# A change to a kernel

A Trainium2 kernel in raw Bass. Each change is traced through the code before it is run; then its result is given, and at the end why.

## The inputs

The reference program's inputs, by name, type and shape:

~~~text
x: float32 [50000, 96]
src: int32 [25000]
dst: int32 [25000]
edge_attr_32: float32 [25000, 32]
edge_attr_96: float32 [25000, 96]
L0_gnn_mW1: float32 [128, 96]
L0_gnn_mb1: float32 [96]
L0_gnn_mW2: float32 [96, 96]
L0_gnn_mb2: float32 [96]
L0_gnn_gW1: float32 [128, 96]
L0_gnn_gb1: float32 [96]
L0_gnn_gW2: float32 [96, 1]
L0_gnn_gb2: float32 [1]
L0_gnn_uW1: float32 [192, 96]
L0_gnn_ub1: float32 [96]
L0_gnn_uW2: float32 [96, 96]
L0_gnn_ub2: float32 [96]
L0_gnn_ln_g: float32 [96]
L0_gnn_ln_b: float32 [96]
L1_gnn_Wq: float32 [96, 96]
L1_gnn_bq: float32 [96]
L1_gnn_Wk: float32 [96, 96]
L1_gnn_bk: float32 [96]
L1_gnn_We: float32 [96, 96]
L1_gnn_be: float32 [96]
L1_gnn_Wv: float32 [96, 96]
L1_gnn_bv: float32 [96]
~~~

## The kernel

This version passes the check below. Parts that the changes do not touch are left out, as marked.

~~~python
from contextlib import ExitStack
import numpy as np
import concourse.bass as bass
from concourse import mybir
P = 128
N, E, D, DE = 50000, 25000, 96, 32
HEADS = 8
HD = D // HEADS
DH = D + HEADS
EJ = 4
EROWS = P * EJ
EGROUPS = -(-E // EROWS)
EFULL = EGROUPS - 1
ETAIL_P = (E - EFULL * EROWS) // EJ
NJ = 8
NROWS = P * NJ
NGROUPS = -(-N // NROWS)
ZJ = 10
ZSTEPS = -(-N // (P * ZJ))
XSLOTS = 4
FIRST = 6
FAR = 1 << 20
BANK = 512
MAGIC = 0x5F3759DF
EPS = 1e-5
F32 = mybir.dt.float32
I32 = mybir.dt.int32
ALU = mybir.AluOpType
ACT = mybir.ActivationFunctionType
assert E % EJ == 0 and EGROUPS == NGROUPS
def sweep(eng, start, stop, front, back, step, slots=2):
    first, last = start + front, stop - back
    last -= (last - first) % slots
    for i in range(start, first):
        step(i, i % slots, False)
    with eng.Fori(first, last - slots + 1, slots) as i:
        for n in range(slots):
            step(i + n if n else i, (first + n) % slots, True)
    for i in range(last, stop):
        step(i, i % slots, False)
def per_slot(i, slot):
    return i * 8 + (16 - 8 * slot)
def per_slot4(i, slot):
    return i * 4 + (16 - 4 * slot)
def build(nc, x, src, dst, ea32, ea96, mW1, mb1, mW2, mb2, gW1, gb1, gW2, gb2, uW1, ub1, uW2, ub2,
          ln_g, ln_b, Wq, bq, Wk, bk, We, be, Wv, bv, ident_c, heads_c, spare_c, bounds_c, out):
    with ExitStack() as ctx:
        def sb(name, shape, dt=F32):
            return ctx.enter_context(nc.sbuf_tensor(name, shape, dt))
        def sem(name):
            return ctx.enter_context(nc.semaphore(name))
        agg_d = nc.dram_tensor("agg_d", [ZSTEPS * P * ZJ, D], F32).ap()
        x1_d = agg_d[0:N, :]
        cont_d = nc.dram_tensor("cont_d", [1, EGROUPS * EROWS + EJ], F32).ap()
        ident = sb("ident", [P, P])
        heads = sb("heads", [D, DH])
        mW1s, gW1s = sb("mW1s", [P, D]), sb("gW1s", [P, D])
        mW2s, gW2c, gW2s = sb("mW2s", [D + 1, D]), sb("gW2c", [D, 1]), sb("gW2s", [D, D])
        uW1x, uW1a, uW2s = sb("uW1x", [D, D]), sb("uW1a", [D, D]), sb("uW2s", [D + 1, D])
# ... lines 60 to 63 left out
        bqs, bks, bes, bvs = sb("bqs", [D, 1]), sb("bks", [D, 1]), sb("bes", [D, 1]), sb("bvs", [DH, 1])
        lng, lnb = sb("lng", [P, D]), sb("lnb", [P, D])
        zeros = sb("zeros", [P, ZJ * D])
        src_i, dst_i, next_i = (sb(n, [P, EGROUPS, EJ], I32) for n in ("src_i", "dst_i", "next_i"))
        group_dst = sb("group_dst", [1, EGROUPS + 1], I32)
        bounds = sb("bounds", [1, 2, NGROUPS], I32)
        counts = sb("counts", [1, 2, EGROUPS])
        pairs = sb("pairs", [1, 2, 2, EGROUPS], I32)
        need = sb("need", [1, 2, 2, EGROUPS], I32)
        need_agg, need_x1 = need[:, :, 0, :], need[:, :, 1, :]
        same = sb("same", [P, EGROUPS, EJ])
        put_at = sb("put_at", [P, EGROUPS, EJ], I32)
        dst_at = sb("dst_at", [P, EGROUPS, EJ], I32)
        rows = sb("rows", [P, EGROUPS * EJ, D])
        BELOW_GROUPS = -(-EGROUPS * NGROUPS // (EJ * D))
        below = (rows[0:1, (EGROUPS - BELOW_GROUPS) * EJ:, :].rearrange("a r f -> a (r f)")[:, 0:EGROUPS * NGROUPS]
                 .rearrange("a (e n) -> a e n", e=EGROUPS))
        x_in = sb("x_in", [P, XSLOTS, NJ * D])
        agg_in = sb("agg_in", [P, 2, NJ * D])
        nT = sb("nT", [D + 1, 2, NJ * P])
        hg, xb, y = (sb(n, [P, 2, NJ * D]) for n in ("hg", "xb", "y"))
        x1o, oo = sb("x1o", [P, 2, NJ * D]), sb("oo", [P, 2, NJ * D])
        bn = sb("bn", [P, 2, NJ, 6])
# ... lines 87 to 89 left out
        ein = sb("ein", [P, XSLOTS, EJ, D + DE])
# ... lines 91 to 96 left out
        seg = sb("seg", [DH, 2, EROWS])
        x1s, fin = (x_in[:, :, k * EJ * D:(k + 1) * EJ * D].rearrange("p s (j f) -> p s j f", j=EJ) for k in range(2))
        x1d = sb("x1d", [P, 2, EJ, D])
        ea = sb("ea", [P, 2, EJ, D])
# ... lines 101 to 109 left out
        ps = ctx.enter_context(nc.psum_tensor("ps", [P, 8, BANK], F32))
        def two_banks(b):
            return ps[:, b:b + 2, 0:EJ * D]
# ... lines 113 to 115 left out
        pads_set = sem("pads_set")
        edge_weights_loaded = sem("edge_weights_loaded")
        weights_loaded, index_loaded = sem("weights_loaded"), sem("index_loaded")
        first_loaded, src_loaded = sem("first_loaded"), sem("src_loaded")
        centre_step = sem("centre_step")
        index_made, same_made, cont_stored = sem("index_made"), sem("same_made"), sem("cont_stored")
        needs_step, needs_made = sem("needs_step"), sem("needs_made")
        weights_made, zeros_stored = sem("weights_made"), sem("zeros_stored")
        xs_gathered = [[sem(f"xs_gathered{t}_{j}") for j in range(EJ)] for t in range(2)]
        ein_loaded = [sem(f"ein_loaded{s}") for s in range(XSLOTS)]
        ein_turned, einT_copied = sem("ein_turned"), sem("einT_copied")
# ... lines 127 to 146 left out
        ea_loaded = [sem("ea_loaded0"), sem("ea_loaded1")]
        cmask_loaded = [sem("cmask_loaded0"), sem("cmask_loaded1")]
        ops_turned, opsT_copied = sem("ops_turned"), sem("opsT_copied")
# ... lines 150 to 154 left out
        cstats_step, croot_step, cnorm_ready = sem("cstats_step"), sem("croot_step"), sem("cnorm_ready")
        fin_made = sem("fin_made")
        out_scattered = [[sem(f"out_scattered{t}_{j}") for j in range(EJ)] for t in range(2)]
        edge_weights = [(ident[:], ident_c), (mW1s[:], mW1), (gW1s[:], gW1), (mW2s[0:D, :], mW2), (gW2c[:], gW2), (uW1a[:], uW1[D:2 * D, :])]
        edge_biases = [(mb1s, mb1), (gb1s, gb1)]
        weights = [(heads, heads_c), (uW1x, uW1[0:D, :]), (Wqs, Wq), (Wks, Wk), (Wes, We)]
        biases = [(ub1s, ub1), (bqs, bq), (bks, bk), (bes, be)]
        EDGE_WEIGHTS = 16 * (len(edge_weights) + len(edge_biases) + 2)
        WEIGHTS = 16 * (len(weights) + len(biases) + 6)
        def slot_total(slot):
            return 16 * len(range(slot, NGROUPS, 2))
        def node_rows(t, g):
            at = min(g * NROWS, N - NROWS) if isinstance(g, int) else g * NROWS
            return t[bass.DynSlice(at, NROWS), :].rearrange("(p j) f -> p (j f)", j=NJ)
        block = ctx.enter_context(nc.Block())
        @block.sync
        def _(sp):
            for a, b, landed in ((0, FIRST, first_loaded), (FIRST, EFULL, src_loaded)):
                sp.dma_start(src_i[:, a:b, :], src[a * EROWS:b * EROWS].rearrange("(g p j) -> p g j", p=P, j=EJ)).then_inc(landed, 16)
            sp.wait_ge(pads_set, 6)
            sp.dma_start(src_i[0:ETAIL_P, EFULL, :], src[EFULL * EROWS:E].rearrange("(p j) -> p j", j=EJ)).then_inc(src_loaded, 16)
            sp.dma_start(dst_i[:, 0:EFULL, :], dst[0:EFULL * EROWS].rearrange("(g p j) -> p g j", p=P, j=EJ)).then_inc(index_loaded, 16)
            sp.dma_start(dst_i[0:ETAIL_P, EFULL, :], dst[EFULL * EROWS:E].rearrange("(p j) -> p j", j=EJ)).then_inc(index_loaded, 16)
            sp.dma_start(next_i[:, 0:EFULL, :], dst[1:EFULL * EROWS + 1].rearrange("(g p j) -> p g j", p=P, j=EJ)).then_inc(index_loaded, 16)
            sp.dma_start(next_i[0:ETAIL_P - 1, EFULL, :], dst[EFULL * EROWS + 1:E - EJ + 1].rearrange("(p j) -> p j", j=EJ)).then_inc(index_loaded, 16)
            sp.dma_start(bounds[:], bounds_c).then_inc(index_loaded, 16)
            sp.dma_start(next_i[ETAIL_P - 1:ETAIL_P, EFULL, 0:EJ - 1], dst[E - EJ + 1:E].rearrange("(a j) -> a j", a=1)).then_inc(index_loaded, 16)
            def edge_step(i, q, inner, zeroing=False):
                s, t = q % 2, (q + 2) % XSLOTS
                if inner or i + 2 < EGROUPS:
                    if inner or i >= 2:
                        sp.wait_ge(ein_turned, i - 1)
                    for j in range(EJ):
                        sp.wait_ge(xs_gathered[s][j], per_slot(i + 2, s))
                    sp.dma_start(ein[:, t, :, 0:D], rows[:, bass.DynSlice(i * EJ + 2 * EJ, EJ), :]).then_inc(ein_loaded[t], 16)
                    if isinstance(i, int) and i + 2 == EFULL:
                        sp.dma_start(ein[0:ETAIL_P, t, :, D:D + DE], ea32[EFULL * EROWS:E, :].rearrange("(p j) f -> p j f", j=EJ)).then_inc(ein_loaded[t], 16)
                    else:
                        sp.dma_start(ein[:, t, :, D:D + DE], ea32[bass.DynSlice(i * EROWS + 2 * EROWS, EROWS), :].rearrange("(p j) f -> p j f", j=EJ)).then_inc(ein_loaded[t], 16)
                if not inner and i == -2:
                    sp.wait_ge(same_made, 1)
                    sp.dma_start(cont_d[:, 0:1], zeros[0:1, 0:1]).then_inc(cont_stored, 16)
                    sp.dma_start(cont_d[:, 1:1 + EGROUPS * EROWS].rearrange("a (g p j) -> (a p) g j", p=P, j=EJ), same[:]).then_inc(cont_stored, 16)
                if inner or -1 <= i < EGROUPS - 1:
                    sp.wait_ge(cont_stored, 32)
                    if inner or i >= 1:
                        sp.wait_ge(scanned, i)
                    sp.dma_start(mask[0:D, 1 - s, :], cont_d[:, bass.DynSlice(i * EROWS + EROWS, EROWS)].broadcast_to([D, EROWS])).then_inc(mask_loaded[1 - s], 16)
                if zeroing:
                    sp.dma_start(agg_d[bass.DynSlice(i * P * ZJ + 2 * P * ZJ, P * ZJ), :].rearrange("(p j) f -> p (j f)", j=ZJ), zeros[:]).then_inc(zeros_stored, 16)
            sweep(sp, -2, ZSTEPS - 2, 4, 0, lambda i, q, inner: edge_step(i, q, inner, True), XSLOTS)
            sweep(sp, ZSTEPS - 2, EGROUPS - 1, 0, 2, edge_step, XSLOTS)
            sp.wait_ge(needs_made, 1)
            def update_step(i, q, inner):
                s = q % 2
                if inner or 0 <= i + 3 < NGROUPS:
                    if inner or i >= 1:
                        sp.wait_ge(xb_made, i)
                    sp.dma_start(x_in[:, (q + 3) % XSLOTS, :], node_rows(x, i + 3)).then_inc(x_loaded[(q + 3) % XSLOTS], 16)
                if inner or 0 <= i + 2 < NGROUPS:
                    if inner or i >= 0:
# ... lines 216 to 234 left out
            def attend_step(i, s, inner):
                if inner or i + 1 < EGROUPS:
                    if inner or i >= 1:
                        sp.wait_ge(ops_turned, i * 3)
                    for j in range(EJ):
                        sp.wait_ge(xd_gathered[1 - s][j], per_slot(i + 1, 1 - s))
                    sp.dma_start(x1d[:, 1 - s, :, :], rows[:, bass.DynSlice(i * EJ + EJ, EJ), :]).then_inc(x1d_loaded[1 - s], 16)
                    if isinstance(i, int) and i + 1 == EFULL:
                        sp.dma_start(ea[0:ETAIL_P, 1 - s, :, :], ea96[EFULL * EROWS:E, :].rearrange("(p j) f -> p j f", j=EJ)).then_inc(ea_loaded[1 - s], 16)
                    else:
                        sp.dma_start(ea[:, 1 - s, :, :], ea96[bass.DynSlice(i * EROWS + EROWS, EROWS), :].rearrange("(p j) f -> p j f", j=EJ)).then_inc(ea_loaded[1 - s], 16)
                if inner or i + 1 < EGROUPS:
                    sp.wait_ge(cont_stored, 32)
                    if inner or i >= 1:
                        sp.wait_ge(cscanned, i)
                    sp.dma_start(mask[:, 1 - s, :], cont_d[:, bass.DynSlice(i * EROWS + EROWS, EROWS)].broadcast_to([DH, EROWS])).then_inc(cmask_loaded[1 - s], 16)
            sweep(sp, -1, EGROUPS - 1, 3, 1, attend_step)
            for j in range(EJ):
# ... lines 253 to 255 left out
        def _(pool):
            def rows_at(index, g, j):
                return bass.IndirectOffsetOnAxis(ap=index[:, g, j:j + 1], axis=0)
            pool.wait_ge(first_loaded, 16)
            for g in range(EGROUPS):
                if g == FIRST:
                    pool.wait_ge(src_loaded, 32)
                if g == EGROUPS - BELOW_GROUPS:
                    pool.wait_ge(needs_step, 6)
                for j in range(EJ):
                    if g >= 2:
                        pool.wait_ge(xs_gathered[g % 2][j], per_slot(g - 2, g % 2))
                    pool.indirect_dma_start(rows[:, g * EJ + j, :], None, x, rows_at(src_i, g, j)).then_inc(xs_gathered[g % 2][j], 16)
            pool.wait_ge(index_made, 2)
            pool.wait_ge(zeros_stored, 16 * ZSTEPS)
            for g in range(EGROUPS):
                pool.wait_ge(agg_copied, g + 1)
                for j in range(EJ):
                    if g >= 2:
                        pool.wait_ge(agg_added[g % 2][j], per_slot(g - 2, g % 2))
                    pool.indirect_dma_start(agg_d, rows_at(put_at, g, j), rows[:, g * EJ + j, :], None,
                                            bounds_check=N - 1, oob_is_err=False).then_inc(agg_added[g % 2][j], 16)
            pool.wait_ge(needs_made, 1)
            for g in range(EGROUPS):
                needs = [pool.value_load(need_x1[0:1, s, g:g + 1], min_val=16, max_val=slot_total(0)) for s in range(2)]
                for j in range(EJ):
                    if g < 2:
                        pool.wait_ge(agg_added[g % 2][j], slot_total(g % 2))
                    else:
                        pool.wait_ge(xd_gathered[g % 2][j], per_slot(g - 2, g % 2))
                for s in range(2):
                    pool.wait_ge(x1_stored[s], needs[s])
                for j in range(EJ):
                    pool.indirect_dma_start(rows[:, g * EJ + j, :], None, x1_d, rows_at(dst_at, g, j)).then_inc(xd_gathered[g % 2][j], 16)
            for s in range(2):
                pool.wait_ge(x1_stored[s], slot_total(s))
            LAG = 8
            for g in range(EGROUPS + LAG):
                if g < EGROUPS:
                    if g >= XSLOTS:
                        pool.wait_ge(ops_turned, 3 * (g - XSLOTS + 1))
                    for j in range(EJ):
                        if g >= 2:
                            pool.wait_ge(x1s_gathered[g % 2][j], per_slot(g - 2, g % 2))
                        pool.indirect_dma_start(x1s[:, g % XSLOTS, j, :], None, x1_d, rows_at(src_i, g, j)).then_inc(x1s_gathered[g % 2][j], 16)
                b = g - LAG
                if b == 0:
                    for s in range(2):
                        pool.wait_ge(out_stored[s], slot_total(s))
                if b >= 0:
                    pool.wait_ge(fin_made, b + 1)
                    for j in range(EJ):
                        if b >= 2:
                            pool.wait_ge(out_scattered[b % 2][j], per_slot(b - 2, b % 2))
                        pool.indirect_dma_start(out, rows_at(put_at, b, j), fin[:, b % XSLOTS, j, :], None,
                                                bounds_check=N - 1, oob_is_err=False).then_inc(out_scattered[b % 2][j], 16)
        @block.tensor
        def _(pe):
            pe.wait_ge(edge_weights_loaded, EDGE_WEIGHTS)
            pe.wait_ge(weights_made, 4)
            def turn(to, of, last=None):
                mmx = pe.transpose(to, of, ident[:, :])
                if last is not None:
                    mmx.then_inc(last, 1)
            def edge_step(i, q, inner):
                s, t = q % 2, (q + 1) % XSLOTS
                if inner or 0 <= i < EGROUPS:
                    pe.wait_ge(einT_copied, i + 1)
                    if inner or i >= 1:
                        pe.wait_ge(gelu_done, i * 2)
                    pe.matmul(ps[0:D, 2, :], mW1s[:, :], einT[:, s, :], start=True, stop=True).then_inc(hidden_summed, 1)
                    pe.matmul(ps[0:D, 3, :], gW1s[:, :], einT[:, s, :], start=True, stop=True).then_inc(hidden_summed, 1)
                if inner or i + 1 < EGROUPS:
                    pe.wait_ge(ein_loaded[t], (i + 1) * 8 + (32 - 8 * t))
                    if inner or i >= 1:
                        pe.wait_ge(einT_copied, i)
                    to = ps[:, 1 - s, :].rearrange("p (c j) -> p j c", j=EJ)
                    for j in range(EJ):
                        turn(to[:, j, :], ein[:, t, j, :], ein_turned if j == EJ - 1 else None)
                if inner or 0 <= i < EGROUPS:
                    pe.wait_ge(gelu_done, i * 2 + 1)
                    if inner or i >= 1:
                        pe.wait_ge(scanned, i)
                    pe.matmul(ps[0:D, 4, :], mW2s[:, :], gm1[:, :], start=True, stop=True).then_inc(message_summed, 1)
                    pe.wait_ge(gelu_done, i * 2 + 2)
                    if inner or i >= 1:
                        pe.wait_ge(tanh_done, i)
                    pe.matmul(ps[0:D, 5, :], gW2s[:, :], gg[:, :], start=True, stop=True).then_inc(gate_summed, 1)
                if inner or i >= 1:
                    pe.wait_ge(scanned, i)
                    if inner or i >= 3:
                        pe.wait_ge(agg_copied, i - 2)
                    of = seg[0:D, 1 - s, :].rearrange("p (c j) -> p j c", j=EJ)
                    for j in range(EJ):
                        m = pe.matmul(ps[:, 6 + (1 - s), j * D:(j + 1) * D], of[:, j, :], uW1a[:, :], start=True, stop=True)
                    m.then_inc(agg_summed, 1)
            sweep(pe, -1, EGROUPS + 1, 4, 2, edge_step, XSLOTS)
            pe.wait_ge(weights_loaded, WEIGHTS)
            pe.wait_ge(weights_made, 7)
            pe.wait_ge(einT_copied, EGROUPS)
            pe.wait_ge(gelu_done, 2 * EGROUPS)
# ... lines 357 to 394 left out
            def attend_step(i, q, inner):
                s = q % 2
                if inner or 0 <= i < EGROUPS:
# ... lines 398 to 402 left out
                    if inner or i >= 1:
                        pe.wait_ge(kq_made, i)
                    pe.matmul(ps[0:D, 4, :], Wqs[:, :], xdT, start=True, stop=True).then_inc(q_summed, 1)
                    if inner or i >= 1:
                        pe.wait_ge(clipped, i)
                    pe.matmul(ps[0:D, 5, :], Wes[:, :], eaT, start=True, stop=True).then_inc(e_summed, 1)
                    if inner or i >= 1:
                        pe.wait_ge(cscanned, i)
                    pe.matmul(ps[0:DH, 6, :], Wvs[:, :], xsT, start=True, stop=True).then_inc(v_summed, 1)
                if inner or i >= 1:
                    pe.wait_ge(cscanned, i)
                    if inner or i >= 2:
                        pe.wait_ge(yc_made, i - 1)
                    of = seg[:, 1 - s, :].rearrange("p (c j) -> p j c", j=EJ)
                    for j in range(EJ):
                        m = pe.transpose(ps[:, 7, j * DH:(j + 1) * DH], of[:, j, :], ident[0:DH, 0:DH])
                    m.then_inc(seg_turned, 1)
                if inner or i + 1 < EGROUPS:
                    for j in range(EJ):
                        pe.wait_ge(x1s_gathered[1 - s][j], per_slot(i + 1, 1 - s))
                    pe.wait_ge(x1d_loaded[1 - s], per_slot(i + 1, 1 - s))
                    pe.wait_ge(ea_loaded[1 - s], per_slot(i + 1, 1 - s))
                    if inner or i >= 0:
                        pe.wait_ge(opsT_copied, i * 3 + 3)
                    for b, (of, t) in enumerate(((x1s, (q + 1) % XSLOTS), (x1d, 1 - s), (ea, 1 - s))):
                        to = ps[0:D, b, :].rearrange("p (c j) -> p j c", j=EJ)
                        for j in range(EJ):
                            turn(to[:, j, :], of[:, t, j, :], ops_turned if j == EJ - 1 else None)
                if inner or 0 <= i < EGROUPS:
                    pe.wait_ge(kqe_made, i + 1)
                    pe.matmul(ps[0:DH, 5, :], heads[:, :], kqe[:, :], start=True, stop=True).then_inc(heads_summed, 1)
            sweep(pe, -1, EGROUPS + 1, 4, 2, attend_step, XSLOTS)
        @block.scalar
        def _(act):
            column = lambda t: t.rearrange("(d a) -> d a", a=1)
            row = lambda t: t.rearrange("(a d) -> a d", a=1)
            for to, of in edge_weights:
                act.dma_start(to, of).then_inc(edge_weights_loaded, 16)
            for to, of in edge_biases:
                act.dma_start(to[:], column(of)).then_inc(edge_weights_loaded, 16)
            act.dma_start(mW2s[D:D + 1, :], row(mb2)).then_inc(edge_weights_loaded, 16)
            act.dma_start(gb2s[:], column(gb2).broadcast_to([D, 1])).then_inc(edge_weights_loaded, 16)
            for to, of in weights:
                act.dma_start(to[:], of).then_inc(weights_loaded, 16)
            for to, of in biases:
                act.dma_start(to[:], column(of)).then_inc(weights_loaded, 16)
            act.dma_start(uW2s[0:D, :], uW2).then_inc(weights_loaded, 16)
            act.dma_start(uW2s[D:D + 1, :], row(ub2)).then_inc(weights_loaded, 16)
            for to, of in ((lng, ln_g), (lnb, ln_b)):
                act.dma_start(to[:], row(of).broadcast_to([P, D])).then_inc(weights_loaded, 16)
            act.wait_ge(pads_set, 6)
            act.dma_start(Wvs[:, 0:D], Wv).then_inc(weights_loaded, 16)
# ... lines 455 to 457 left out
            def edge_step(i, s, inner):
                if inner or i >= 0:
                    act.wait_ge(hidden_summed, i * 2 + 1)
                    if inner or i >= 1:
                        act.wait_ge(message_summed, i)
                    act.activation(gm[:, :], ps[0:D, 2, :], ACT.Gelu, bias=mb1s[:, 0:1]).then_inc(gelu_done, 1)
                    act.wait_ge(hidden_summed, i * 2 + 2)
                    if inner or i >= 1:
                        act.wait_ge(gate_summed, i)
                    act.activation(gg[:, :], ps[0:D, 3, :], ACT.Gelu, bias=gb1s[:, 0:1]).then_inc(gelu_done, 1)
                if inner or i + 1 < EGROUPS:
                    act.wait_ge(ein_turned, i + 2)
                    if inner or i >= 1:
                        act.wait_ge(hidden_summed, i * 2)
                    act.activation(einT[:, 1 - s, :], ps[:, 1 - s, :], ACT.Copy).then_inc(einT_copied, 1)
                if inner or i >= 0:
                    act.wait_ge(gate_summed, i + 1)
                    if inner or i >= 1:
                        act.wait_ge(gated, i)
                    act.activation(gate[:, :], ps[0:D, 5, :], ACT.Tanh, bias=gb2s[:, 0:1], scale=0.5).then_inc(tanh_done, 1)
# ... lines 478 to 496 left out
                def output(a, b):
                    if inner or i >= 5:
                        for j in range(a, b):
                            o = act.activation(oo[:, 1 - s, j * D:(j + 1) * D], x1o[:, 1 - s, j * D:(j + 1) * D], ACT.Identity,
                                               scale=nscale[:, k, 2, j:j + 1])
                        if b == NJ:
                            o.then_inc(out_made, 1)
# ... lines 504 to 544 left out
            sweep(act, -1, EGROUPS + 3, 8, 4, attend_step, XSLOTS)
        @block.vector
        def _(dve):
            dve.memset(src_i[:, EFULL, :], 0).then_inc(pads_set, 1)
            dve.memset(dst_i[:, EFULL, :], FAR).then_inc(pads_set, 1)
            dve.memset(next_i[:, EFULL, :], FAR).then_inc(pads_set, 1)
            dve.memset(zeros[:, :], 0.0).then_inc(pads_set, 1)
            dve.memset(Wvs[:, :], 0.0).then_inc(pads_set, 1)
            dve.memset(bvs[:, :], 1.0).then_inc(pads_set, 1)
            dve.memset(nT[D:D + 1, :, :], 1.0).then_inc(weights_made, 1)
            dve.memset(hidden[0][D:D + 1, :], 1.0).then_inc(weights_made, 1)
            dve.wait_ge(index_loaded, 16 * 6)
            dve.tensor_tensor(same[:, :, :], dst_i[:, :, :], next_i[:, :, :], ALU.is_equal).then_inc(same_made, 1)
            dve.tensor_scalar(dst_at[:, :, :], dst_i[:, :, :], N - 1, None, ALU.min).then_inc(index_made, 1)
            dve.wait_ge(same_made, 1)
            dve.scalar_tensor_tensor(put_at[:, :, :], same[:, :, :], float(FAR), dst_i[:, :, :], ALU.mult, ALU.add).then_inc(index_made, 1)
            dve.wait_ge(pads_set, 6)
            dve.wait_ge(edge_weights_loaded, EDGE_WEIGHTS)
            dve.tensor_scalar(gW2s[:, :], zeros[0:D, 0:D], gW2c[:, 0:1], None, ALU.add).then_inc(weights_made, 1)
            dve.tensor_scalar(mW2s[:, :], mW2s[:, :], 0.5, None, ALU.mult).then_inc(weights_made, 1)
            dve.tensor_scalar(gb2s[:, :], gb2s[:, :], 0.5, None, ALU.mult).then_inc(weights_made, 1)
            wide = [1, EGROUPS, NGROUPS]
            def centre_update():
                dve.wait_ge(weights_loaded, WEIGHTS)
                dve.tensor_scalar(centre[:, :], ident[0:D, 0:D], -1.0 / D, None, ALU.add).then_inc(weights_made, 1)
                dve.tensor_reduce(uW2m[:, 0:1], uW2s[:, :], mybir.AxisListType.X, ALU.add).then_inc(centre_step, 1)
                dve.wait_ge(centre_step, 1)
                dve.tensor_scalar(uW2m[:, 1:2], uW2m[:, 0:1], 1.0 / D, None, ALU.mult).then_inc(centre_step, 1)
                dve.wait_ge(centre_step, 2)
                dve.tensor_scalar(uW2s[:, :], uW2s[:, :], uW2m[:, 1:2], None, ALU.subtract).then_inc(weights_made, 1)
            def needs(part):
                if part == 0:
                    dve.memset(group_dst[:, EGROUPS:], FAR).then_inc(needs_step, 1)
                    dve.tensor_copy(group_dst[:, 0:EGROUPS], dst_i[0:1, :, 0]).then_inc(needs_step, 1)
                    dve.wait_ge(needs_step, 2)
                    dve.tensor_tensor(below[:, :, :], group_dst[:, 0:EGROUPS].unsqueeze(1).broadcast_to(wide),
                                      bounds[:, 0, :].unsqueeze(2).broadcast_to(wide), ALU.is_lt).then_inc(needs_step, 1)
                if part == 2:
                    dve.wait_ge(needs_step, 4)
                    dve.tensor_tensor(below[:, :, :], bounds[:, 1, :].unsqueeze(1).broadcast_to(wide),
                                      group_dst[:, 1:].unsqueeze(2).broadcast_to(wide), ALU.is_le).then_inc(needs_step, 1)
                if part in (1, 3):
                    dve.wait_ge(needs_step, 2 + part)
                    dve.tensor_reduce(counts[:, part // 2, :], below[:, :, :], mybir.AxisListType.X, ALU.add).then_inc(needs_step, 1)
                if part == 3:
                    dve.wait_ge(needs_step, 6)
                    dve.tensor_scalar(pairs[:, 0, :, :], counts[:, :, :], 2.0, 1.0, ALU.max, ALU.add).then_inc(needs_step, 1)
                    dve.tensor_scalar(pairs[:, 1, :, :], counts[:, :, :], 2.0, None, ALU.max).then_inc(needs_step, 1)
                    dve.wait_ge(needs_step, 8)
                    dve.tensor_scalar(pairs[:], pairs[:], 1, None, ALU.arith_shift_right).then_inc(needs_step, 1)
                    dve.wait_ge(needs_step, 9)
                    dve.tensor_scalar(need[:], pairs[:], 16, None, ALU.mult).then_inc(needs_made, 1)
            dve.wait_ge(weights_made, 5)
            def edge_step(i, s, inner):
                if inner or i < EGROUPS:
                    dve.wait_ge(tanh_done, i + 1)
                    dve.wait_ge(message_summed, i + 1)
                    dve.scalar_tensor_tensor(ps[0:D, 4, :], gate[:, :], 1.0, ps[0:D, 4, :], ALU.add, ALU.mult).then_inc(gated, 1)
                    dve.wait_ge(gated, i + 1)
                    dve.wait_ge(mask_loaded[s], per_slot(i, s))
                    if inner or i >= 2:
                        dve.wait_ge(agg_summed, i - 1)
                    if inner or i >= 1:
                        dve.wait_ge(scanned, i)
                    before = seg[0:D, 1 - s, EROWS - 1:EROWS] if inner or i >= 1 else 0.0
                    dve.tensor_tensor_scan(seg[0:D, s, :], mask[0:D, s, :], ps[0:D, 4, :], before, ALU.mult, ALU.add).then_inc(scanned, 1)
                if inner or i >= 1:
                    dve.wait_ge(agg_summed, i)
                    dve.tensor_copy(rows[:, bass.DynSlice(i * EJ - EJ, EJ), :],
                                    ps[:, 6 + (1 - s), 0:EJ * D].rearrange("p (j f) -> p j f", j=EJ)).then_inc(agg_copied, 1)
                if not inner and i < 4:
                    needs(i)
                if not inner and i == 3:
                    centre_update()
# ... lines 619 to 621 left out
            def rows_of(t, s):
                return t[:, s, :].rearrange("p (j f) -> p j f", j=NJ)
# ... lines 624 to 646 left out
            NORM_OPS = 14
            NSTEPS = NORM_OPS + 5
            def root_base(i):
                return i * NSTEPS + 1
# ... lines 651 to 653 left out
                def norm(k):
                    norm_op(k, mdif[:, :, :], sqs[:, :, :], (nv[:, 0:2, :], nv[:, :, :]), nvar[:, :, :],
                            nroot[:, :, :], nhalf[:, :, :], root_step, root_base(i))
# ... lines 657 to 734 left out
                def norm(k):
                    if inner or 2 <= i < EGROUPS + 2:
                        norm_op(k, cdif[:, :], csqs[:, :], (cv[:, :], cv[:, :]), cvar[:, :], croot[:, :],
                                chalf[:, :], croot_step, i * 18 - 33)
# ... lines 739 to 818 left out
_ORDER = ["x", "src", "dst", "edge_attr_32", "edge_attr_96"] + [
# ... lines 820 to 831 left out
def kernel(**inputs):
    import concourse.bacc as bacc
    from concourse.bass_utils import run_bass_kernel_spmd
    nc = bacc.Bacc("TRN2", target_bir_lowering=False, num_devices=1)
    arrays = {f"in_{n}": np.ascontiguousarray(inputs[n]) for n in _ORDER} | shape_constants()
    args = [nc.dram_tensor(n, a.shape, mybir.dt.from_np(a.dtype), kind="ExternalInput").ap() for n, a in arrays.items()]
    out = nc.dram_tensor("out", [N, D], F32, kind="ExternalOutput").ap()
    build(nc, *args, out)
    return run_bass_kernel_spmd(nc, [arrays], core_ids=[0]).results[0]["out"]
~~~

## The check

Each version is built for the chip and then run in the instruction-level simulator with its race detector on. The run must end, and the outputs must be finite and agree with the reference within bounds. A version can fail by a data race, a semaphore race, a deadlock, NaN or inf, wrong values, a read of memory that it has not written, or a refusal by the build. The simulator fills memory that was never written with NaN and refuses most reads of bytes that still belong to an earlier tile. The race detector takes semaphore waits and drains, with what follows from them, as order. Queue order serves between TensorE's matmuls and transposes, except in the row-tile case below; on another engine it does not order a compute instruction's write after an earlier compute instruction's read, whatever the distance. It also counts as data races, when nothing orders them, two engines on one PSUM bank and 32-partition quadrant, reads included; two matmuls from different row tiles of one tiling mode into one bank and quadrant; and two Pool instructions in which different Q7 cores both read or both write the same 16 partitions, the cores being counted from each operand's start partition. A wait on an engine's compute instruction covers its earlier compute instructions. Most reads of SBUF or PSUM bytes last written under another tensor's name are refused, padding included.

## Change 1, to the kernel above

~~~diff
--- before.py
+++ after.py
@@ -11,14 +11,17 @@
 EROWS = P * EJ
 EGROUPS = -(-E // EROWS)
 EFULL = EGROUPS - 1
-ETAIL_P = (E - EFULL * EROWS) // EJ
+ETAIL = E - EFULL * EROWS
+ETAIL_J, ETAIL_P = ETAIL // P, ETAIL % P
+ETILES = EGROUPS * EJ
+TQ = 96
+TFULL, TTAIL = E // P, E % P
 NJ = 8
 NROWS = P * NJ
 NGROUPS = -(-N // NROWS)
 ZJ = 10
 ZSTEPS = -(-N // (P * ZJ))
 XSLOTS = 4
-FIRST = 6
 FAR = 1 << 20
 BANK = 512
 MAGIC = 0x5F3759DF
@@ -27,7 +30,7 @@
 I32 = mybir.dt.int32
 ALU = mybir.AluOpType
 ACT = mybir.ActivationFunctionType
-assert E % EJ == 0 and EGROUPS == NGROUPS
+assert EGROUPS == NGROUPS and 2 * TQ < TFULL < ETILES and ETAIL_P
 def sweep(eng, start, stop, front, back, step, slots=2):
     first, last = start + front, stop - back
     last -= (last - first) % slots
@@ -64,14 +67,13 @@
         bqs, bks, bes, bvs = sb("bqs", [D, 1]), sb("bks", [D, 1]), sb("bes", [D, 1]), sb("bvs", [DH, 1])
         lng, lnb = sb("lng", [P, D]), sb("lnb", [P, D])
         zeros = sb("zeros", [P, ZJ * D])
-        src_i, dst_i, next_i = (sb(n, [P, EGROUPS, EJ], I32) for n in ("src_i", "dst_i", "next_i"))
+        src_i = sb("src_i", [P, EGROUPS, EJ], I32)
         group_dst = sb("group_dst", [1, EGROUPS + 1], I32)
         bounds = sb("bounds", [1, 2, NGROUPS], I32)
         counts = sb("counts", [1, 2, EGROUPS])
         pairs = sb("pairs", [1, 2, 2, EGROUPS], I32)
         need = sb("need", [1, 2, 2, EGROUPS], I32)
         need_agg, need_x1 = need[:, :, 0, :], need[:, :, 1, :]
-        same = sb("same", [P, EGROUPS, EJ])
         put_at = sb("put_at", [P, EGROUPS, EJ], I32)
         dst_at = sb("dst_at", [P, EGROUPS, EJ], I32)
         rows = sb("rows", [P, EGROUPS * EJ, D])
@@ -80,6 +82,9 @@
                  .rearrange("a (e n) -> a e n", e=EGROUPS))
         x_in = sb("x_in", [P, XSLOTS, NJ * D])
         agg_in = sb("agg_in", [P, 2, NJ * D])
+        tile_rows = x_in[0:TQ, :, :].rearrange("q s f -> q (s f)").rearrange("q (n h p) -> q n h p", h=3, p=P)
+        src_r, dst_r, next_r = (tile_rows[:, n].bitcast(I32) for n in range(3))
+        src_f, dst_f, same_f, put_f = (tile_rows[:, n] for n in range(3, 7))
         nT = sb("nT", [D + 1, 2, NJ * P])
         hg, xb, y = (sb(n, [P, 2, NJ * D]) for n in ("hg", "xb", "y"))
         x1o, oo = sb("x1o", [P, 2, NJ * D]), sb("oo", [P, 2, NJ * D])
@@ -116,7 +121,9 @@
         pads_set = sem("pads_set")
         edge_weights_loaded = sem("edge_weights_loaded")
         weights_loaded, index_loaded = sem("weights_loaded"), sem("index_loaded")
-        first_loaded, src_loaded = sem("first_loaded"), sem("src_loaded")
+        first_loaded, src_loaded, ident_loaded = sem("first_loaded"), sem("src_loaded"), sem("ident_loaded")
+        src_cast, src_turned, src_made = sem("src_cast"), sem("src_turned"), sem("src_made")
+        dst_cast, put_cast, dst_turned = sem("dst_cast"), sem("put_cast"), sem("dst_turned")
         centre_step = sem("centre_step")
         index_made, same_made, cont_stored = sem("index_made"), sem("same_made"), sem("cont_stored")
         needs_step, needs_made = sem("needs_step"), sem("needs_made")
@@ -155,7 +162,7 @@
         cstats_step, croot_step, cnorm_ready = sem("cstats_step"), sem("croot_step"), sem("cnorm_ready")
         fin_made = sem("fin_made")
         out_scattered = [[sem(f"out_scattered{t}_{j}") for j in range(EJ)] for t in range(2)]
-        edge_weights = [(ident[:], ident_c), (mW1s[:], mW1), (gW1s[:], gW1), (mW2s[0:D, :], mW2), (gW2c[:], gW2), (uW1a[:], uW1[D:2 * D, :])]
+        edge_weights = [(mW1s[:], mW1), (gW1s[:], gW1), (mW2s[0:D, :], mW2), (gW2c[:], gW2), (uW1a[:], uW1[D:2 * D, :])]
         edge_biases = [(mb1s, mb1), (gb1s, gb1)]
         weights = [(heads, heads_c), (uW1x, uW1[0:D, :]), (Wqs, Wq), (Wks, Wk), (Wes, We)]
         biases = [(ub1s, ub1), (bqs, bq), (bks, bk), (bes, be)]
@@ -169,16 +176,18 @@
         block = ctx.enter_context(nc.Block())
         @block.sync
         def _(sp):
-            for a, b, landed in ((0, FIRST, first_loaded), (FIRST, EFULL, src_loaded)):
-                sp.dma_start(src_i[:, a:b, :], src[a * EROWS:b * EROWS].rearrange("(g p j) -> p g j", p=P, j=EJ)).then_inc(landed, 16)
-            sp.wait_ge(pads_set, 6)
-            sp.dma_start(src_i[0:ETAIL_P, EFULL, :], src[EFULL * EROWS:E].rearrange("(p j) -> p j", j=EJ)).then_inc(src_loaded, 16)
-            sp.dma_start(dst_i[:, 0:EFULL, :], dst[0:EFULL * EROWS].rearrange("(g p j) -> p g j", p=P, j=EJ)).then_inc(index_loaded, 16)
-            sp.dma_start(dst_i[0:ETAIL_P, EFULL, :], dst[EFULL * EROWS:E].rearrange("(p j) -> p j", j=EJ)).then_inc(index_loaded, 16)
-            sp.dma_start(next_i[:, 0:EFULL, :], dst[1:EFULL * EROWS + 1].rearrange("(g p j) -> p g j", p=P, j=EJ)).then_inc(index_loaded, 16)
-            sp.dma_start(next_i[0:ETAIL_P - 1, EFULL, :], dst[EFULL * EROWS + 1:E - EJ + 1].rearrange("(p j) -> p j", j=EJ)).then_inc(index_loaded, 16)
+            def tile_load(to, of, base, landed):
+                sp.dma_start(to[:, 1, :], of[base + TQ * P:base + 2 * TQ * P].rearrange("(q p) -> q p", p=P)).then_inc(landed, 16)
+                sp.dma_start(to[0:TFULL - 2 * TQ, 2, :], of[base + 2 * TQ * P:base + TFULL * P].rearrange("(q p) -> q p", p=P)).then_inc(landed, 16)
+                sp.dma_start(to[TFULL - 2 * TQ:TFULL - 2 * TQ + 1, 2, 0:TTAIL - base], of[base + TFULL * P:E].rearrange("(a p) -> a p", a=1)).then_inc(landed, 16)
+            sp.dma_start(src_r[:, 0, :], src[0:TQ * P].rearrange("(q p) -> q p", p=P)).then_inc(first_loaded, 16)
+            sp.dma_start(dst_r[:, 0, :], dst[0:TQ * P].rearrange("(q p) -> q p", p=P)).then_inc(index_loaded, 16)
+            sp.dma_start(next_r[:, 0, :], dst[1:TQ * P + 1].rearrange("(q p) -> q p", p=P)).then_inc(index_loaded, 16)
+            sp.wait_ge(pads_set, 3)
+            tile_load(src_r, src, 0, src_loaded)
+            tile_load(dst_r, dst, 0, index_loaded)
+            tile_load(next_r, dst, 1, index_loaded)
             sp.dma_start(bounds[:], bounds_c).then_inc(index_loaded, 16)
-            sp.dma_start(next_i[ETAIL_P - 1:ETAIL_P, EFULL, 0:EJ - 1], dst[E - EJ + 1:E].rearrange("(a j) -> a j", a=1)).then_inc(index_loaded, 16)
             def edge_step(i, q, inner, zeroing=False):
                 s, t = q % 2, (q + 2) % XSLOTS
                 if inner or i + 2 < EGROUPS:
@@ -188,15 +197,17 @@
                         sp.wait_ge(xs_gathered[s][j], per_slot(i + 2, s))
                     sp.dma_start(ein[:, t, :, 0:D], rows[:, bass.DynSlice(i * EJ + 2 * EJ, EJ), :]).then_inc(ein_loaded[t], 16)
                     if isinstance(i, int) and i + 2 == EFULL:
-                        sp.dma_start(ein[0:ETAIL_P, t, :, D:D + DE], ea32[EFULL * EROWS:E, :].rearrange("(p j) f -> p j f", j=EJ)).then_inc(ein_loaded[t], 16)
+                        sp.dma_start(ein[:, t, 0:ETAIL_J, D:D + DE], ea32[EFULL * EROWS:TFULL * P, :].rearrange("(j p) f -> p j f", p=P)).then_inc(ein_loaded[t], 16)
+                        sp.dma_start(ein[0:ETAIL_P, t, ETAIL_J, D:D + DE], ea32[TFULL * P:E, :]).then_inc(ein_loaded[t], 16)
                     else:
-                        sp.dma_start(ein[:, t, :, D:D + DE], ea32[bass.DynSlice(i * EROWS + 2 * EROWS, EROWS), :].rearrange("(p j) f -> p j f", j=EJ)).then_inc(ein_loaded[t], 16)
+                        sp.dma_start(ein[:, t, :, D:D + DE], ea32[bass.DynSlice(i * EROWS + 2 * EROWS, EROWS), :].rearrange("(j p) f -> p j f", p=P)).then_inc(ein_loaded[t], 16)
                 if not inner and i == -2:
                     sp.wait_ge(same_made, 1)
                     sp.dma_start(cont_d[:, 0:1], zeros[0:1, 0:1]).then_inc(cont_stored, 16)
-                    sp.dma_start(cont_d[:, 1:1 + EGROUPS * EROWS].rearrange("a (g p j) -> (a p) g j", p=P, j=EJ), same[:]).then_inc(cont_stored, 16)
+                    sp.dma_start(cont_d[:, 1:1 + 2 * TQ * P].rearrange("a (h q p) -> (a q) h p", h=2, p=P), same_f[:, 0:2, :]).then_inc(cont_stored, 16)
+                    sp.dma_start(cont_d[:, 1 + 2 * TQ * P:1 + ETILES * P].rearrange("a (q p) -> (a q) p", p=P), same_f[0:ETILES - 2 * TQ, 2, :]).then_inc(cont_stored, 16)
                 if inner or -1 <= i < EGROUPS - 1:
-                    sp.wait_ge(cont_stored, 32)
+                    sp.wait_ge(cont_stored, 48)
                     if inner or i >= 1:
                         sp.wait_ge(scanned, i)
                     sp.dma_start(mask[0:D, 1 - s, :], cont_d[:, bass.DynSlice(i * EROWS + EROWS, EROWS)].broadcast_to([D, EROWS])).then_inc(mask_loaded[1 - s], 16)
@@ -240,11 +251,12 @@
                         sp.wait_ge(xd_gathered[1 - s][j], per_slot(i + 1, 1 - s))
                     sp.dma_start(x1d[:, 1 - s, :, :], rows[:, bass.DynSlice(i * EJ + EJ, EJ), :]).then_inc(x1d_loaded[1 - s], 16)
                     if isinstance(i, int) and i + 1 == EFULL:
-                        sp.dma_start(ea[0:ETAIL_P, 1 - s, :, :], ea96[EFULL * EROWS:E, :].rearrange("(p j) f -> p j f", j=EJ)).then_inc(ea_loaded[1 - s], 16)
+                        sp.dma_start(ea[:, 1 - s, 0:ETAIL_J, :], ea96[EFULL * EROWS:TFULL * P, :].rearrange("(j p) f -> p j f", p=P)).then_inc(ea_loaded[1 - s], 16)
+                        sp.dma_start(ea[0:ETAIL_P, 1 - s, ETAIL_J, :], ea96[TFULL * P:E, :]).then_inc(ea_loaded[1 - s], 16)
                     else:
-                        sp.dma_start(ea[:, 1 - s, :, :], ea96[bass.DynSlice(i * EROWS + EROWS, EROWS), :].rearrange("(p j) f -> p j f", j=EJ)).then_inc(ea_loaded[1 - s], 16)
+                        sp.dma_start(ea[:, 1 - s, :, :], ea96[bass.DynSlice(i * EROWS + EROWS, EROWS), :].rearrange("(j p) f -> p j f", p=P)).then_inc(ea_loaded[1 - s], 16)
                 if inner or i + 1 < EGROUPS:
-                    sp.wait_ge(cont_stored, 32)
+                    sp.wait_ge(cont_stored, 48)
                     if inner or i >= 1:
                         sp.wait_ge(cscanned, i)
                     sp.dma_start(mask[:, 1 - s, :], cont_d[:, bass.DynSlice(i * EROWS + EROWS, EROWS)].broadcast_to([DH, EROWS])).then_inc(cmask_loaded[1 - s], 16)
@@ -256,17 +268,17 @@
         def _(pool):
             def rows_at(index, g, j):
                 return bass.IndirectOffsetOnAxis(ap=index[:, g, j:j + 1], axis=0)
-            pool.wait_ge(first_loaded, 16)
+            pool.wait_ge(src_made, 1)
             for g in range(EGROUPS):
-                if g == FIRST:
-                    pool.wait_ge(src_loaded, 32)
+                if g == TQ // EJ:
+                    pool.wait_ge(src_made, 2)
                 if g == EGROUPS - BELOW_GROUPS:
-                    pool.wait_ge(needs_step, 6)
+                    pool.wait_ge(needs_step, 5)
                 for j in range(EJ):
                     if g >= 2:
                         pool.wait_ge(xs_gathered[g % 2][j], per_slot(g - 2, g % 2))
                     pool.indirect_dma_start(rows[:, g * EJ + j, :], None, x, rows_at(src_i, g, j)).then_inc(xs_gathered[g % 2][j], 16)
-            pool.wait_ge(index_made, 2)
+            pool.wait_ge(index_made, 3)
             pool.wait_ge(zeros_stored, 16 * ZSTEPS)
             for g in range(EGROUPS):
                 pool.wait_ge(agg_copied, g + 1)
@@ -311,12 +323,26 @@
                                                 bounds_check=N - 1, oob_is_err=False).then_inc(out_scattered[b % 2][j], 16)
         @block.tensor
         def _(pe):
-            pe.wait_ge(edge_weights_loaded, EDGE_WEIGHTS)
-            pe.wait_ge(weights_made, 4)
             def turn(to, of, last=None):
                 mmx = pe.transpose(to, of, ident[:, :])
                 if last is not None:
                     mmx.then_inc(last, 1)
+            def turn_tiles(at, of, parts, last):
+                for h in parts:
+                    n = min(TQ, ETILES - h * TQ)
+                    m = pe.transpose(at[:, h * TQ:h * TQ + n], of[0:n, h, :], ident[0:n, 0:n])
+                m.then_inc(last, 1)
+            pe.wait_ge(ident_loaded, 16)
+            pe.wait_ge(src_cast, 1)
+            turn_tiles(ps[:, 7, :], src_f, (0,), src_turned)
+            pe.wait_ge(src_cast, 2)
+            turn_tiles(ps[:, 7, :], src_f, (1, 2), src_turned)
+            pe.wait_ge(dst_cast, 1)
+            turn_tiles(ps[:, 6, 0:ETILES], dst_f, (0, 1, 2), dst_turned)
+            pe.wait_ge(put_cast, 1)
+            turn_tiles(ps[:, 6, ETILES:2 * ETILES], put_f, (0, 1, 2), dst_turned)
+            pe.wait_ge(edge_weights_loaded, EDGE_WEIGHTS)
+            pe.wait_ge(weights_made, 4)
             def edge_step(i, q, inner):
                 s, t = q % 2, (q + 1) % XSLOTS
                 if inner or 0 <= i < EGROUPS:
@@ -326,12 +352,11 @@
                     pe.matmul(ps[0:D, 2, :], mW1s[:, :], einT[:, s, :], start=True, stop=True).then_inc(hidden_summed, 1)
                     pe.matmul(ps[0:D, 3, :], gW1s[:, :], einT[:, s, :], start=True, stop=True).then_inc(hidden_summed, 1)
                 if inner or i + 1 < EGROUPS:
-                    pe.wait_ge(ein_loaded[t], (i + 1) * 8 + (32 - 8 * t))
+                    pe.wait_ge(ein_loaded[t], (i + 1) * 8 + (32 - 8 * t) + (0 if inner or i + 1 < EFULL else 16))
                     if inner or i >= 1:
                         pe.wait_ge(einT_copied, i)
-                    to = ps[:, 1 - s, :].rearrange("p (c j) -> p j c", j=EJ)
                     for j in range(EJ):
-                        turn(to[:, j, :], ein[:, t, j, :], ein_turned if j == EJ - 1 else None)
+                        turn(ps[:, 1 - s, j * P:(j + 1) * P], ein[:, t, j, :], ein_turned if j == EJ - 1 else None)
                 if inner or 0 <= i < EGROUPS:
                     pe.wait_ge(gelu_done, i * 2 + 1)
                     if inner or i >= 1:
@@ -345,9 +370,11 @@
                     pe.wait_ge(scanned, i)
                     if inner or i >= 3:
                         pe.wait_ge(agg_copied, i - 2)
-                    of = seg[0:D, 1 - s, :].rearrange("p (c j) -> p j c", j=EJ)
+                    if not inner and i == 1:
+                        pe.wait_ge(index_made, 3)
+                        pe.wait_ge(src_made, 2)
                     for j in range(EJ):
-                        m = pe.matmul(ps[:, 6 + (1 - s), j * D:(j + 1) * D], of[:, j, :], uW1a[:, :], start=True, stop=True)
+                        m = pe.matmul(ps[:, 6 + (1 - s), j * D:(j + 1) * D], seg[0:D, 1 - s, j * P:(j + 1) * P], uW1a[:, :], start=True, stop=True)
                     m.then_inc(agg_summed, 1)
             sweep(pe, -1, EGROUPS + 1, 4, 2, edge_step, XSLOTS)
             pe.wait_ge(weights_loaded, WEIGHTS)
@@ -413,21 +440,19 @@
                     pe.wait_ge(cscanned, i)
                     if inner or i >= 2:
                         pe.wait_ge(yc_made, i - 1)
-                    of = seg[:, 1 - s, :].rearrange("p (c j) -> p j c", j=EJ)
                     for j in range(EJ):
-                        m = pe.transpose(ps[:, 7, j * DH:(j + 1) * DH], of[:, j, :], ident[0:DH, 0:DH])
+                        m = pe.transpose(ps[:, 7, j * DH:(j + 1) * DH], seg[:, 1 - s, j * P:(j + 1) * P], ident[0:DH, 0:DH])
                     m.then_inc(seg_turned, 1)
                 if inner or i + 1 < EGROUPS:
                     for j in range(EJ):
                         pe.wait_ge(x1s_gathered[1 - s][j], per_slot(i + 1, 1 - s))
                     pe.wait_ge(x1d_loaded[1 - s], per_slot(i + 1, 1 - s))
-                    pe.wait_ge(ea_loaded[1 - s], per_slot(i + 1, 1 - s))
+                    pe.wait_ge(ea_loaded[1 - s], per_slot(i + 1, 1 - s) + (0 if inner or i + 1 < EFULL else 16))
                     if inner or i >= 0:
                         pe.wait_ge(opsT_copied, i * 3 + 3)
                     for b, (of, t) in enumerate(((x1s, (q + 1) % XSLOTS), (x1d, 1 - s), (ea, 1 - s))):
-                        to = ps[0:D, b, :].rearrange("p (c j) -> p j c", j=EJ)
                         for j in range(EJ):
-                            turn(to[:, j, :], of[:, t, j, :], ops_turned if j == EJ - 1 else None)
+                            turn(ps[0:D, b, j * P:(j + 1) * P], of[:, t, j, :], ops_turned if j == EJ - 1 else None)
                 if inner or 0 <= i < EGROUPS:
                     pe.wait_ge(kqe_made, i + 1)
                     pe.matmul(ps[0:DH, 5, :], heads[:, :], kqe[:, :], start=True, stop=True).then_inc(heads_summed, 1)
@@ -436,6 +461,7 @@
         def _(act):
             column = lambda t: t.rearrange("(d a) -> d a", a=1)
             row = lambda t: t.rearrange("(a d) -> a d", a=1)
+            act.dma_start(ident[:], ident_c).then_inc(ident_loaded, 16)
             for to, of in edge_weights:
                 act.dma_start(to, of).then_inc(edge_weights_loaded, 16)
             for to, of in edge_biases:
@@ -545,19 +571,35 @@
             sweep(act, -1, EGROUPS + 3, 8, 4, attend_step, XSLOTS)
         @block.vector
         def _(dve):
-            dve.memset(src_i[:, EFULL, :], 0).then_inc(pads_set, 1)
-            dve.memset(dst_i[:, EFULL, :], FAR).then_inc(pads_set, 1)
-            dve.memset(next_i[:, EFULL, :], FAR).then_inc(pads_set, 1)
+            dve.memset(src_r[:, 2, :], 0).then_inc(pads_set, 1)
+            dve.memset(dst_r[:, 2, :], FAR).then_inc(pads_set, 1)
+            dve.memset(next_r[:, 2, :], FAR).then_inc(pads_set, 1)
             dve.memset(zeros[:, :], 0.0).then_inc(pads_set, 1)
             dve.memset(Wvs[:, :], 0.0).then_inc(pads_set, 1)
             dve.memset(bvs[:, :], 1.0).then_inc(pads_set, 1)
+            flat = lambda t: t[:, :, :].rearrange("p g j -> p (g j)")
+            dve.wait_ge(first_loaded, 16)
+            dve.tensor_copy(src_f[:, 0, :], src_r[:, 0, :]).then_inc(src_cast, 1)
             dve.memset(nT[D:D + 1, :, :], 1.0).then_inc(weights_made, 1)
+            dve.wait_ge(src_turned, 1)
+            dve.tensor_copy(flat(src_i)[:, 0:TQ], ps[:, 7, 0:TQ]).then_inc(src_made, 1)
+            dve.wait_ge(src_loaded, 48)
+            dve.wait_ge(pads_set, 3)
+            dve.tensor_copy(src_f[:, 1:3, :], src_r[:, 1:3, :]).then_inc(src_cast, 1)
             dve.memset(hidden[0][D:D + 1, :], 1.0).then_inc(weights_made, 1)
-            dve.wait_ge(index_loaded, 16 * 6)
-            dve.tensor_tensor(same[:, :, :], dst_i[:, :, :], next_i[:, :, :], ALU.is_equal).then_inc(same_made, 1)
-            dve.tensor_scalar(dst_at[:, :, :], dst_i[:, :, :], N - 1, None, ALU.min).then_inc(index_made, 1)
+            dve.wait_ge(index_loaded, 16 * 9)
+            dve.tensor_tensor(same_f, dst_r, next_r, ALU.is_equal).then_inc(same_made, 1)
+            dve.tensor_copy(dst_f, dst_r).then_inc(dst_cast, 1)
             dve.wait_ge(same_made, 1)
-            dve.scalar_tensor_tensor(put_at[:, :, :], same[:, :, :], float(FAR), dst_i[:, :, :], ALU.mult, ALU.add).then_inc(index_made, 1)
+            dve.wait_ge(dst_cast, 1)
+            dve.scalar_tensor_tensor(put_f, same_f, float(FAR), dst_f, ALU.mult, ALU.add).then_inc(put_cast, 1)
+            dve.wait_ge(src_turned, 2)
+            dve.tensor_copy(flat(src_i)[:, TQ:ETILES], ps[:, 7, TQ:ETILES]).then_inc(src_made, 1)
+            dve.wait_ge(dst_turned, 1)
+            dve.tensor_scalar(flat(dst_at), ps[:, 6, 0:ETILES], float(N - 1), None, ALU.min).then_inc(index_made, 1)
+            dve.tensor_copy(group_dst[:, 0:EGROUPS], ps[0:1, 6, 0:ETILES].rearrange("a (g j) -> a g j", j=EJ)[:, :, 0]).then_inc(index_made, 1)
+            dve.wait_ge(dst_turned, 2)
+            dve.tensor_copy(flat(put_at), ps[:, 6, ETILES:2 * ETILES]).then_inc(index_made, 1)
             dve.wait_ge(pads_set, 6)
             dve.wait_ge(edge_weights_loaded, EDGE_WEIGHTS)
             dve.tensor_scalar(gW2s[:, :], zeros[0:D, 0:D], gW2c[:, 0:1], None, ALU.add).then_inc(weights_made, 1)
@@ -575,24 +617,24 @@
             def needs(part):
                 if part == 0:
                     dve.memset(group_dst[:, EGROUPS:], FAR).then_inc(needs_step, 1)
-                    dve.tensor_copy(group_dst[:, 0:EGROUPS], dst_i[0:1, :, 0]).then_inc(needs_step, 1)
-                    dve.wait_ge(needs_step, 2)
+                    dve.wait_ge(index_made, 3)
+                    dve.wait_ge(needs_step, 1)
                     dve.tensor_tensor(below[:, :, :], group_dst[:, 0:EGROUPS].unsqueeze(1).broadcast_to(wide),
                                       bounds[:, 0, :].unsqueeze(2).broadcast_to(wide), ALU.is_lt).then_inc(needs_step, 1)
                 if part == 2:
-                    dve.wait_ge(needs_step, 4)
+                    dve.wait_ge(needs_step, 3)
                     dve.tensor_tensor(below[:, :, :], bounds[:, 1, :].unsqueeze(1).broadcast_to(wide),
                                       group_dst[:, 1:].unsqueeze(2).broadcast_to(wide), ALU.is_le).then_inc(needs_step, 1)
                 if part in (1, 3):
-                    dve.wait_ge(needs_step, 2 + part)
+                    dve.wait_ge(needs_step, 1 + part)
                     dve.tensor_reduce(counts[:, part // 2, :], below[:, :, :], mybir.AxisListType.X, ALU.add).then_inc(needs_step, 1)
                 if part == 3:
-                    dve.wait_ge(needs_step, 6)
+                    dve.wait_ge(needs_step, 5)
                     dve.tensor_scalar(pairs[:, 0, :, :], counts[:, :, :], 2.0, 1.0, ALU.max, ALU.add).then_inc(needs_step, 1)
                     dve.tensor_scalar(pairs[:, 1, :, :], counts[:, :, :], 2.0, None, ALU.max).then_inc(needs_step, 1)
+                    dve.wait_ge(needs_step, 7)
+                    dve.tensor_scalar(pairs[:], pairs[:], 1, None, ALU.arith_shift_right).then_inc(needs_step, 1)
                     dve.wait_ge(needs_step, 8)
-                    dve.tensor_scalar(pairs[:], pairs[:], 1, None, ALU.arith_shift_right).then_inc(needs_step, 1)
-                    dve.wait_ge(needs_step, 9)
                     dve.tensor_scalar(need[:], pairs[:], 16, None, ALU.mult).then_inc(needs_made, 1)
             dve.wait_ge(weights_made, 5)
             def edge_step(i, s, inner):
~~~

### Trace

1. The diff, in order.
- Constants: ETAIL=424, ETAIL_J=3, ETAIL_P=40, ETILES=196, TQ=96, TFULL=195, TTAIL=40. FIRST goes.
- `dst_i`, `next_i`, `same` go. Seven views of `x_in[0:96]` come: `src_r`, `dst_r`, `next_r` (I32), `src_f`, `dst_f`, `same_f`, `put_f`.
- Semaphores: `ident_loaded`, `src_cast`, `src_turned`, `src_made`, `dst_cast`, `put_cast`, `dst_turned`. `ident` leaves `edge_weights`.
- SP: index loads by tile rows; the ea32/ea96 layout becomes `(j p)`, with tails as two DMAs; the `cont_d` store becomes two DMAs (total 48).
- Pool: waits on `src_made`, `needs_step` 5, `index_made` 3.
- PE: `turn_tiles` into PSUM banks 7 and 6; plain column slices in turns; tail waits +16; an `index_made`/`src_made` wait at i=1.
- ACT: `ident` DMA first.
- DVE: casts, PSUM copies to `src_i`, `dst_at`, `group_dst`, `put_at`; `needs` renumbered.

2. Shapes. `x_in` has 4*768=3072 floats per partition, and 3*128=384 per n gives n=8, with indices 0 to 6 used. The assertion 192 < 195 < 196 holds. `tile_load` with base 0 takes rows 96..191, then 3 rows (24576 to 24960), then row 3 of h=2 with 40 elements. With base 1 the last piece is 25000-24961=39 elements into `0:39`. Element 24999 of `next_r` keeps FAR, so its `same_f` is 0 and its row is written. Pads compare FAR with FAR, giving 1 and `put_f`=2*FAR, which stays out of bounds. All values stay below 2^24, hence exact in fp32.

3. Are the pads ordered before the tail loads? SP has `sp.wait_ge(pads_set, 3)`, and the three h=2 memsets are the first three DVE increments. The h=0 loads before that wait touch other bytes. Counts: `first_loaded` 16; `src_loaded` 3 DMAs, 48; `index_loaded` 1+1+3+3+1=9, matching `16 * 9`. These close.

4. Does `x_in` get reloaded with node rows while a view is in use? SP passes `sp.wait_ge(needs_made, 1)` first. That increment comes from DVE after its waits on `src_turned` 2 and `dst_turned` 2, so the PE reads are over. SP itself has waited `cont_stored` 48 for the stores that read `same_f`. The printed part of update_step shows the load after that wait, so it closes.

5. Bank 7. PE: `pe.wait_ge(src_cast, 1)`, transpose of `src_f[0:96,0,:]` into columns 0..95, `src_turned` 1. DVE: `dve.wait_ge(src_turned, 1)`, then reads `ps[:, 7, 0:TQ]`, and later casts h=1,2 with `src_cast` 2. PE writes columns 96..195 only after `pe.wait_ge(src_cast, 2)`. A wait on that DVE cast covers the earlier DVE read, so PE's second write to bank 7 cannot meet the first read. DVE's second read waits `src_turned` 2. Bank 7 closes, by the position of the second cast after the read.

6. Bank 6, by the same question: what keeps PE's second write off DVE's first read? PE:
- `pe.wait_ge(dst_cast, 1)`, dst transposes to columns 0..195, `dst_turned` 1;
- `pe.wait_ge(put_cast, 1)`, put transposes to columns 196..391, `dst_turned` 2.

DVE order:
- same_f, `dst_cast` 1;
- put_f, `put_cast` 1;
- `dve.wait_ge(src_turned, 2)`, copy from bank 7;
- `dve.wait_ge(dst_turned, 1)`, `dve.tensor_scalar(flat(dst_at), ps[:, 6, 0:ETILES], ...)`, `index_made` 1;
- `group_dst` copy from `ps[0:1, 6, 0:ETILES]`, `index_made` 2;
- `dve.wait_ge(dst_turned, 2)`, `put_at` copy.

Here `put_cast` is incremented before the bank 6 reads, not after them. Once `dst_turned` is 1, PE may have `put_cast` already satisfied and start the put transposes, while DVE starts the `dst_at` read.

7. Can another edge order them? PE's only waits before the put transposes are `ident_loaded`, `src_cast` 1 and 2, `dst_cast` 1 and `put_cast` 1. All the DVE increments among them precede the `dst_at` read in DVE order. On the DVE side, the read needs only `dst_turned` 1, which PE raises before the put transposes; the wait for 2 comes after both reads. So neither order is enforced.

The columns are disjoint (0..195 against 196..391), but 392 floats are 1568 bytes, all within the 2 KiB bank 6. The transposes write all 128 partitions, and the `dst_at` read takes all 128. The Trainium skill's PSUM page says a TensorE write and a VectorE access on one bank and 32-partition quadrant at once raise PSUM_COLLISION even at disjoint columns; guarding must be by bank and quadrant. The check counts that as a data race. This is a finding on the structure of the waits, whatever the timing.

8. Is the K=4 transpose for h=2 a row-tile problem? Its operands start at partition 0, as do the K=96 ones. No two matmuls come from different row tiles of one tiling mode, so it does not matter.

9. `ident` readers: PE waits `ident_loaded`. DVE's `centre_update` reads `ident` after waiting `src_turned`, which PE raised after its own `ident_loaded` wait; ordered. EDGE_WEIGHTS is formed from `len(edge_weights)`, now one shorter, as are the DMAs; it agrees.

10. `needs_step`: memset 1, is_lt 2, reduce (waits 2) 3, is_le (waits 3) 4, reduce (waits 4) 5, two pairs 7, shift 8, then need. Pool waits 5, the last read of `below`. `group_dst` readers wait `index_made` 3. These agree.

11. Tail counts. Group 48 uses ein slot 0: 13 visits*32=416, plus 16; PE waits 48*8+32+16=432. The ea slot 0: 25*16=400, plus 16; PE waits per_slot(48,0)+16=416. Both agree. `cont_stored` receives 3 DMAs, 48. Edge order is `(j p)` in masks, segments and loads alike, since element (g*4+j)*128+p sits at column j*128+p. Pool's split at g=24 uses column 96, matching the first `src_made`.

12. Later use of banks 6 and 7 by `agg_summed` matmuls first happens at i=1, after `index_made` 3 and `src_made` 2; closed. Banks 0 to 5 do not overlap.

13. Weighing: shapes, counts and values agree. The one unclosed access is the put transpose into bank 6 against the `dst_at` and `group_dst` reads, which no wait orders on any schedule. No refusal or hang is seen ahead of it. The forecast is a data race reported on PSUM bank 6 between TensorE and VectorE.

Verdict before the run: it fails with a data race (chance of passing: 4 in 100).

### Result

The version failed with a data race.

~~~text
PsumBankConflict: PSUM bank conflict (core 0): DVE READ(ps) and the earlier PE WRITE(ps) both use PSUM bank 6, partitions 0-31, and nothing orders them: the earlier instruction is PE instruction #8 and engine DVE is only synchronized with PE instructions through #6.
Prior Instruction I-6387 :  PE Matmult out=[dt.float32@ps_set+3364:[[4096, 128], [1, 96]]] in=[dt.float32@ident_set:[[128, 96], [1, 96]], dt.float32@x_in_set+2432:[[3072, 96], [1, 128]]] start_tensor_calc=True stop_tensor_calc=True is_transpose=True tile_size=(128, 128) tile_position=(0, 0) 
Current Instruction I-8285 : DVE TensorScalarPtr wait:S[dst_turned]>=1 out=[dt.int32@dst_at_set:[[196, 128], [1, 196]]] in=[dt.float32@ps_set+3072:[[4096, 128], [1, 196]], 49999] op0=AluOpType.min reverse0=False op1=AluOpType.bypass reverse1=False apply_transpose=False is_tensor_scalar_addr=False is_scalar_tensor_tensor=False is_tensor_tensor_scan=False negate_second_output=False  update:S[index_made]++1
~~~

## Trying a fix

Steps 6 and 7 found it: PE #8 is the h=1 put transpose (3364 = 3072 + 196 + 96), while the `dst_at` read waits only for `dst_turned` 1, PE #6. PE must wait for `index_made` 2, after both bank 6 reads, before writing put columns.

~~~diff
--- before.py
+++ after.py
@@ -341,4 +341,5 @@
             turn_tiles(ps[:, 6, 0:ETILES], dst_f, (0, 1, 2), dst_turned)
             pe.wait_ge(put_cast, 1)
+            pe.wait_ge(index_made, 2)
             turn_tiles(ps[:, 6, ETILES:2 * ETILES], put_f, (0, 1, 2), dst_turned)
             pe.wait_ge(edge_weights_loaded, EDGE_WEIGHTS)
~~~

`index_made` 2 comes with the `group_dst` copy, so both bank 6 reads end before the put transposes. Those reads need only `dst_turned` 1, already raised, so no wait cycle forms. The third increment follows `dst_turned` 2 and thus the new wait. Bank 7 and the later bank 6 matmuls have their own waits. The counts, tails and `x_in` reuse recount correctly; what remains is a second fault in left-out lines. Chance of passing: 88 in 100.

The patched version passed the check.

The pass confirms that no reported conflict or hang remains; the patched version was not run on a chip. The patch cures the fault: both reads of the dst columns now precede the put transposes. It gives up the overlap of those transposes with the reads, which the same bank and quadrants do not allow. "both bank 6 reads" is short by one: `put_at` is a third, held by `dst_turned` 2. The wait on `put_cast` is now implied.

## Why change 1 failed

The deciding rule, in the Trainium skill's PSUM page and in the check, goes by bank and quadrant, not by column. Before the change the index data did not pass through PSUM, so there was no transpose of it for a VectorE read to meet.

A chip is exposed too: the skill page measured PSUM_COLLISION and wrong reads at disjoint columns when such accesses overlap. This kernel on a chip: not run.

The trace in hindsight. The forecast was right. Steps 6 and 7 decided it and hold: `put_cast` precedes the bank 6 reads, and `dst_turned` 1 precedes the put transposes. Recounted and agreeing: 196 tiles, 9 index DMAs, `needs_step` 8, tail totals 432 and 416. The patched version's pass settles, for the simulator, the doubts on `x_in` reuse, bank 7, the short transposes and the tail counts, all unchanged there. Step 4 leaned partly on update_step, whose lines are left out in part.

To carry over. When TensorE writes a second result into a PSUM bank whose first result VectorE still has to read, check that TensorE's wait is on, or follows from, an increment raised by that read or by a later VectorE compute instruction or drain, or that the read waits for the second write to finish; disjoint columns in the same quadrants do not separate the two.
